# A change to a kernel

A Trainium2 kernel in raw Bass for eight cores. Each change is traced through the code before it is run; then its result is given, and at the end why.

## The inputs

From the reference program:

~~~python
kernel_name = 'mk_seq_preln_d1_jaxref_1024_8fc87c'
def setup_inputs(seed: int = 0):
    np.random.seed(seed)
    _w = jnp.asarray
    def _L0_attn_setup():
        import jax, jax.numpy as jnp
        import numpy as np
        import math
        N_HEADS, D_HEAD, D_MODEL = (16, 64, 1024)
        B, S = (4, 2048)
        NEG_MASK = -100000.0
        key = jax.random.key(seed)
        ks = jax.random.split(key, 9)
        bound = math.sqrt(6.0 / (D_MODEL + D_HEAD))
        def w(k):
            return jax.random.uniform(k, (N_HEADS, D_MODEL, D_HEAD), jnp.float32, -bound, bound)
        return {'x': jax.random.normal(ks[0], (B, S, D_MODEL), jnp.float32), 'Q_w': w(ks[1]), 'Q_b': jnp.zeros((N_HEADS, D_HEAD), jnp.float32), 'K_w': w(ks[2]), 'K_b': jnp.zeros((N_HEADS, D_HEAD), jnp.float32), 'V_w': w(ks[3]), 'V_b': jnp.zeros((N_HEADS, D_HEAD), jnp.float32), 'O_w': jax.random.uniform(ks[4], (N_HEADS, D_HEAD, D_MODEL), jnp.float32, -bound, bound), 'O_b': jnp.zeros((D_MODEL,), jnp.float32)}
    _L0_attn_in = _L0_attn_setup()
    def _L0_ffn_setup():
        import jax, jax.numpy as jnp
        import numpy as np
        B, S, D_MODEL, D_HIDDEN = (4, 2048, 1024, 4096)
        def act_quant(x):
            scale = 127.0 / jnp.clip(jnp.max(jnp.abs(x), axis=-1, keepdims=True), 1e-05)
            return jnp.clip(jnp.round(x * scale), -128, 127) / scale
        def weight_quant(w):
            scale = 1.0 / jnp.clip(jnp.mean(jnp.abs(w)), 1e-05)
            return jnp.clip(jnp.round(w * scale), -1, 1) / scale
        def bit_linear(x, w):
            xq = x + jax.lax.stop_gradient(act_quant(x) - x)
            wq = w + jax.lax.stop_gradient(weight_quant(w) - w)
            return jnp.einsum('bsd,hd->bsh', xq, wq)
        def depthwise_conv1d(x_bcl, w, b):
            y = jax.lax.conv_general_dilated(x_bcl, w, window_strides=(1,), padding=[(1, 1)], dimension_numbers=('NCH', 'OIH', 'NCH'), feature_group_count=x_bcl.shape[1])
            return y + b[None, :, None]
        key = jax.random.key(seed)
        ks = jax.random.split(key, 5)
        lim1 = 1.0 / np.sqrt(D_MODEL)
        lim2 = 1.0 / np.sqrt(D_HIDDEN)
        limc = 1.0 / np.sqrt(3.0)
        return {'x': jax.random.normal(ks[0], (B, S, D_MODEL), dtype=jnp.float32), 'w1': jax.random.uniform(ks[1], (D_HIDDEN, D_MODEL), jnp.float32, -lim1, lim1), 'conv_w': jax.random.uniform(ks[2], (D_HIDDEN, 1, 3), jnp.float32, -limc, limc), 'conv_b': jax.random.uniform(ks[3], (D_HIDDEN,), jnp.float32, -limc, limc), 'w2': jax.random.uniform(ks[4], (D_MODEL, D_HIDDEN), jnp.float32, -lim2, lim2)}
    _L0_ffn_in = _L0_ffn_setup()
    _d = {
        "L0_attn_x": _L0_attn_in["x"],
        "L0_attn_Q_w": _L0_attn_in["Q_w"],
        "L0_attn_Q_b": _L0_attn_in["Q_b"],
        "L0_attn_K_w": _L0_attn_in["K_w"],
        "L0_attn_K_b": _L0_attn_in["K_b"],
        "L0_attn_V_w": _L0_attn_in["V_w"],
        "L0_attn_V_b": _L0_attn_in["V_b"],
        "L0_attn_O_w": _L0_attn_in["O_w"],
        "L0_attn_O_b": _L0_attn_in["O_b"],
        "L0_ffn_w1": _L0_ffn_in["w1"],
        "L0_ffn_conv_w": _L0_ffn_in["conv_w"],
        "L0_ffn_conv_b": _L0_ffn_in["conv_b"],
        "L0_ffn_w2": _L0_ffn_in["w2"],
    }
    _x0 = _d["L0_attn_x"]
    _d["L0_attn_x"] = jax.random.normal(jax.random.fold_in(jax.random.key(seed), 1), (16, 2048, 1024), dtype=_x0.dtype)
    del _x0
    return _d
~~~

## The kernel

This version passes the check below. Parts that the changes do not touch are left out, as marked.

~~~python
import contextlib
import numpy as np
import concourse.bass as bass
import concourse.mybir as mybir
from concourse.bass_utils import run_bass_kernel_spmd
F32 = mybir.dt.float32
BF16 = mybir.dt.bfloat16
F8 = mybir.dt.float8e4
AF = mybir.ActivationFunctionType
ALU = mybir.AluOpType
AX = mybir.AxisListType
MAGIC = float(np.float32(3 * 2.0 ** 22))
D = 1024
# ... lines 14 to 16 left out
EPS = 1e-5
def build_program(nseq, S):
    NP = S // 512
    NT = S // 128
    nc = bass.Bass("TRN2", target_bir_lowering=False)
    def din(name, shape, dt=F32):
        return nc.dram_tensor(name, shape, dt, kind="ExternalInput").ap()
    t_x = din("x", [nseq, S, D])
    t_wq4 = din("wq4", [4, 128, 8192])
    t_qb = din("qbias", [128, 8])
    t_kb = din("kbias", [128, 8])
# ... lines 28 to 34 stand in the diff
    t_tri = din("trimask", [128, 128], BF16)
# ... lines 36 to 41 stand in the diff
        return es.enter_context(nc.semaphore(name))
    def sb(name, shape, dt):
        return es.enter_context(nc.sbuf_tensor(name, shape, dt))
    ident_bf = sb("c_idb", [128, 128], BF16)
    ident_f32 = sb("c_idf", [128, 128], F32)
    trimask = sb("c_tri", [128, 128], BF16)
    ones8s = sb("c_o8", [128, 64], BF16)
    ones128 = sb("c_on", [128, 128], F32)
    pasum = sb("c_pa", [128, 66], F32)
    qb_t = sb("c_qb", [128, 8], F32)
# ... lines 52 to 58 stand in the diff
    sw2_bc = sb("c_s2", [128, 1], F32)
    mw2_bc = sb("c_m2", [128, 1], F32)
    magic_bc = sb("c_mg", [128, 1], F32)
    mhalf = sb("c_mh", [128, 2], F32)
    nmagic_bc = sb("c_nmg", [128, 1], F32)
    const_in = sem("const_in")
    const_cast = sem("const_cast")
    with nc.Block() as blk:
        @blk.sync
        def _(sync):
            sync.dma_start(out=ident_bf[:, :], in_=t_idb[:, :]).then_inc(const_in, 16)
            sync.dma_start(out=ident_f32[:, :], in_=t_idf[:, :]).then_inc(const_in, 16)
            sync.dma_start(out=trimask[:, :], in_=t_tri[:, :]).then_inc(const_in, 16)
# ... lines 72 to 80 stand in the diff
            gpsimd.dma_start(out=ob_b[:, :], in_=t_ob.broadcast_to([128, D])).then_inc(const_cast, 16)
            gpsimd.wait_ge(const_cast, 32)
        @blk.vector
        def _(vector):
            vector.memset(ones128[:, :], 1.0)
# ... lines 86 to 94 stand in the diff
    a_var = sem("a_var")
    a_pow = sem("a_pow")
    a_norm = sem("a_norm")
    u_mm = sem("u_mm")
    u_ev = sem("u_ev")
    b_sq = sem("b_sq")
# ... lines 101 to 109 left out
    w_absload = [sem("w_absload0"), sem("w_absload1")]
    w_abs = sem("w_abs")
    g_sum = sem("g_sum")
    g_scale = sem("g_scale")
    q_load = [sem("q_load0"), sem("q_load1")]
    q_mul = sem("q_mul")
    q_clip = sem("q_clip")
    q_done = sem("q_done")
    q_store = [sem("q_store0"), sem("q_store1")]
# ... lines 119 to 126 stand in the diff
        if s == 0 and c == 2:
            us.append(("ws", 0))
# ... lines 129 to 135 left out
    class Schedule:
        def __init__(self, s):
# ... lines 138 to 158 left out
            for p in range(NP):
                n = 32 * (p + 1)
                if p < NP - 1:
# ... lines 162 to 167 stand in the diff
                for j in range(n):
# ... lines 169 to 191 left out
            for p in range(NP - 2):
                n = 32 * (p + 1)
                lo = max(self.end[("tp", 4 * p + 7)], step_no[(p, 0, 0)] + 1) + 1
# ... lines 195 to 216 stand in the diff
        c0 = s * NP
        with contextlib.ExitStack() as st:
            def alloc(name, shape, dt):
                return st.enter_context(nc.sbuf_tensor(f"{name}{s}", shape, dt))
            Q_sb = alloc("a_Q", [128, 8 * S], BF16)
# ... lines 222 to 233 stand in the diff
            zrec = alloc("b_zr", [128, 8], F32)
# ... lines 235 to 243 stand in the diff
            AVps = st.enter_context(nc.psum_tensor(f"b_av{s}", [128, 1024], F32))
            Fps = [st.enter_context(nc.psum_tensor(f"b_f{k}_{s}", [128, 512], F32)) for k in range(2)]
# ... lines 246 to 254 left out
            def mmn(u):
                return m_base[s] + sc.mm_no[u] + 1
# ... lines 257 to 259 left out
            def _(sync):
# ... lines 261 to 279 left out
                if s == 0:
                    for k in range(8):
# ... lines 282 to 298 stand in the diff
                    for k in range(4):
# ... lines 300 to 304 left out
                for r in range(2 * NP):
                    if s == 0 and r == 2:
                        for k in range(2):
# ... lines 308 to 320 stand in the diff
                            gpsimd.wait_ge(g_scale, i // 32 + 1)
                        gpsimd.wait_ge(q_load[i % 2], 16 * (i // 2 + 1))
                        gpsimd.tensor_scalar(qi, qi, sw[:, 0:1], MAGIC,
                                             ALU.mult, ALU.add).then_inc(q_mul, 1)
# ... lines 325 to 334 left out
            def _(tensor):
                def unit(u, a, b):
# ... lines 337 to 341 left out
                    for k in range(a, b):
# ... lines 343 to 352 left out
                                tensor.wait_ge(u_ev, ev(("tp", 4 * u[1] + 3)))
# ... lines 354 to 382 left out
                        elif kind == "o":
                            if k == 0:
                                tensor.wait_ge(u_ev, ev(("at", u[1] // 4, 7)))
                                tensor.wait_ge(a_oload, 16 * (s + 1))
# ... lines 387 to 392 stand in the diff
                                               start=True, stop=True)
                    if b == SIZE[kind] and kind not in ("qb", "kb"):
                        mm.then_inc(u_mm, 1)
# ... lines 396 to 446 left out
            def _(scalar):
# ... lines 448 to 465 left out
                def root(c):
                    scalar.wait_ge(b_prod, c0 + c + 1)
                    scalar.activation(smf[0:8, 4:5], smf[0:8, 3:4], AF.Sqrt).then_inc(b_sqrt, 1)
                def loads_at(slot):
# ... lines 470 to 477 left out
                    for n in sc.sums[slot]:
                        if n < 32:
# ... lines 480 to 492 stand in the diff
                    if hp == 0 and kc == 0:
                        scalar.wait_ge(u_ev, ev(("cb", p)))
# ... lines 495 to 508 left out
            def _(vector):
                def n_stats(c, b, i):
                    u, h = 4 * c + 2 * b + i // 2, i % 2
                    if h == 0:
                        vector.wait_ge(a_xload[u % 2], ld(u, False))
                    vector.bn_stats(bns[:, (b * 4 + i) * 6:(b * 4 + i + 1) * 6],
                                    xt[:, (u % 2) * D + h * 512:(u % 2) * D + (h + 1) * 512]).then_inc(a_stat, 1)
# ... lines 516 to 536 left out
                def n_norm(u):
                    b, i = (u % 4) // 2, u % 2
                    if u >= 2:
                        vector.wait_ge(u_mm, mmn(("tp", u - 2)))
                    vector.tensor_scalar(xh[:, i * D:(i + 1) * D], xt[:, i * D:(i + 1) * D],
                                         mv[:, b * 4 + 2 * i:b * 4 + 2 * i + 1],
                                         nst[:, b * 8 + 6 + i:b * 8 + 7 + i],
                                         ALU.subtract, ALU.mult).then_inc(a_norm, 1)
# ... lines 545 to 565 left out
                def evacuate(u):
# ... lines 567 to 620 left out
                    elif kind == "o":
                        h = u[2]
                        x0 = (u[1] % 2) * D + h * 512
                        vector.wait_ge(b_xob, s * NT + u[1] + 1)
                        if s == 0 and u[1] == 0 and h == 0:
# ... lines 626 to 637 stand in the diff
                            ti = 0 if u[0] == "qb" else 1
# ... lines 639 to 672 left out
                for i in range(NSTEP):
# ... lines 674 to 676 left out
# ... lines 677 to 682 stand in the diff
                            vector.reduce_sum(pasum[:, n:n + 1], wst[:, (n % 2) * D:(n % 2 + 1) * D],
# ... lines 684 to 724 stand in the diff
        if t + 2 < T:
            m_order += [("tp", 2 * t + 4), ("tp", 2 * t + 5), ("g", t + 2)]
    m_no = {e: n for n, e in enumerate(m_order)}
    MN = len(m_order)
    def w2_at(k):
        m = k - 32 - LAG
# ... lines 731 to 737 stand in the diff
        r0 = s * MN
        with contextlib.ExitStack() as st:
            def alloc(name, shape, dt):
                return st.enter_context(nc.sbuf_tensor(f"{name}{s}", shape, dt))
            hps = [st.enter_context(nc.psum_tensor(f"c_hp{k}_{s}", [128, 512], F32)) for k in range(3)]
# ... lines 743 to 750 stand in the diff
# ... lines 751 to 769 left out
            def mr(e):
# ... lines 771 to 779 stand in the diff
                                   ).then_inc(f_w2load[c], 16)
                for i in range(4 * T):
                    t, b = divmod(i, 4)
                    sync.wait_ge(f_fin, s * 4 * T + i + 1)
# ... lines 784 to 786 left out
                for b in range(4):
                    sync.wait_ge(f_out[b], 16 * T * (s + 1))
            @blk.gpsimd
            def _(gpsimd):
# ... lines 791 to 805 stand in the diff
            def _(tensor):
                def shared(e):
                    if r0 + m_no[e] > 0:
                        tensor.wait_ge(m_read, r0 + m_no[e])
                def norm_tp(u):
                    tensor.wait_ge(d_round, u0 + u + 1)
                    shared(("tp", u))
                    for c in range(8):
                        tp = tensor.transpose(mpb16[:, c * 128:(c + 1) * 128],
                                              cxm[:, (u % 2) * D + c * 128:(u % 2) * D + (c + 1) * 128],
                                              ident_bf[:, :])
                    tp.then_inc(d_tp, 1)
                def norm_g(j):
                    tensor.wait_ge(d_gdiag, j0 + j + 1)
                    shared(("g", j))
                    tensor.matmul(mps[:, 0:256], ones128[:, :], gdg[:, :],
# ... lines 822 to 833 stand in the diff
                                           xq[t % 4][:, fc * 258:(fc + 1) * 258],
                                           start=(fc == 0), stop=(fc == 7))
                    mm.then_inc(f_w1mm, 1)
# ... lines 837 to 844 stand in the diff
                                           Hr[:, (k % 4) * 258 + jj:(k % 4) * 258 + jj + 256],
                                           start=(jj == 0), stop=(jj == 2))
                    mm.then_inc(f_conv, 1)
# ... lines 848 to 862 left out
                def chain_a(t):
# ... lines 864 to 868 left out
                    tp.then_inc(f_ctp, 1)
                def chain_b(t):
                    tensor.wait_ge(f_s2, j0 + t + 1)
# ... lines 872 to 881 stand in the diff
# ... lines 882 to 899 left out
            def _(scalar):
                def silu(k):
                    scalar.wait_ge(f_conv, k0 + k + 1)
                    if k >= HB:
                        scalar.wait_ge(f_hmul, (k0 + k - HB) // 2 + 1)
                    sl = (k % HB) * 256
                    scalar.activation(Hb2[:, sl:sl + 256], hps[k % 3][:, 0:256], AF.Silu,
                                      bias=cb_t[:, k % 32:k % 32 + 1]).then_inc(f_silu, 1)
                def magic(j, i):
                    scalar.wait_ge(d_scale, j0 + j + 1)
                    scalar.activation(cxt[:, i * D:(i + 1) * D], cxt[:, i * D:(i + 1) * D],
                                      AF.Identity, scale=nst[:, 14 + i:15 + i],
                                      bias=magic_bc[:, 0:1]).then_inc(d_magic, 1)
# ... lines 913 to 927 stand in the diff
# ... lines 928 to 934 left out
            def _(vector):
                def n_stats(j, i):
                    u, h = 2 * j + i // 2, i % 2
                    vector.bn_stats(bns[:, i * 6:(i + 1) * 6],
                                    x2[:, u * D + h * 512:u * D + (h + 1) * 512]).then_inc(d_stat, 1)
                def n_rstd(j):
                    vector.wait_ge(d_stat, 4 * (j0 + j + 1))
                    for i in range(2):
                        vector.bn_aggr(mv[:, 2 * i:2 * i + 2], bns[:, i * 12:(i + 1) * 12])
                    vector.drain()
                    vector.tensor_scalar_add(
                        nst.rearrange("p (a b) -> p a b", a=1)[:, :, 0:2],
                        mv.rearrange("p (i two) -> p two i", two=2)[:, 1:2, :], EPS
                    ).then_inc(d_var, 1)
                def n_newton(j):
                    vector.wait_ge(d_pow, j0 + j + 1)
                    vector.tensor_mul(nst[:, 4:6], nst[:, 2:4], nst[:, 2:4])
                    vector.drain()
                    vector.tensor_mul(nst[:, 4:6], nst[:, 4:6], nst[:, 0:2])
                    vector.drain()
                    vector.tensor_scalar(nst[:, 4:6], nst[:, 4:6], -0.5, 1.5, ALU.mult, ALU.add)
                    vector.drain()
                    vector.tensor_mul(nst[:, 6:8], nst[:, 2:4], nst[:, 4:6])
                    vector.drain()
                def n_norm(j, i):
                    u = 2 * j + i
                    if u >= 2:
                        vector.wait_ge(d_round, u0 + u - 1)
                    vector.tensor_scalar(cxt[:, i * D:(i + 1) * D], x2[:, u * D:(u + 1) * D],
                                         mv[:, 2 * i:2 * i + 1], nst[:, 6 + i:7 + i],
                                         ALU.subtract, ALU.mult).then_inc(d_norm, 1)
                def n_amax(j, i):
                    vector.wait_ge(d_norm, u0 + 2 * j + i + 1)
                    vector.reduce_max(nst[:, 8 + i:9 + i], cxt[:, i * D:(i + 1) * D],
                                      axis=AX.X, apply_absolute_value=True)
                def n_scale(j):
# ... lines 971 to 976 left out
                    vector.drain()
# ... lines 978 to 992 stand in the diff
                    if i == 0 and j > 0:
                        vector.tensor_copy(col(j - 1, 257, 258), src[:, :, 0:1])
                    if i == 1 and j + 1 < T:
# ... lines 996 to 1019 stand in the diff
                                      G1[t % 4][:, :]).then_inc(f_h, 1)
# ... lines 1021 to 1074 left out
                def final(t, b):
                    v, h = divmod(b, 2)
                    u = 2 * t + v
                    if j0 + t > 0:
                        vector.wait_ge(f_out[b], 16 * (j0 + t))
                    vector.wait_ge(f_w2mm, k0 + (t + 1) * 32)
                    vector.scalar_tensor_tensor(
                        obuf[:, b * 512:(b + 1) * 512], ops[:, b * 512:(b + 1) * 512],
# ... lines 1083 to 1101 stand in the diff
                    if fin_t >= 0:
# ... lines 1103 to 1122 left out
                    if j < T:
# ... lines 1124 to 1140 left out
                        if hc == 27 and j == T - 1:
# ... lines 1142 to 1150 stand in the diff
_CACHE = {}
# ... lines 1152 to 1156 left out
def kernel(L0_attn_x, L0_attn_Q_w, L0_attn_Q_b, L0_attn_K_w, L0_attn_K_b,
# ... lines 1158 to 1161 left out
    B, S, _ = x.shape
# ... lines 1163 to 1169 left out
    asf = lambda a: np.ascontiguousarray(np.asarray(a, dtype=np.float32))
    q4 = [asf(w).transpose(1, 0, 2).reshape(8, 128, 8, 128).transpose(1, 2, 0, 3).reshape(128, 8 * D)
          for w in (L0_attn_Q_w, L0_attn_K_w)]
    q4.append(asf(L0_attn_V_w).transpose(1, 0, 2).reshape(8, 128, 2, 512).transpose(1, 2, 0, 3).reshape(128, 8 * D))
# ... lines 1174 to 1179 stand in the diff
        "qbias": np.ascontiguousarray(asf(L0_attn_Q_b).reshape(8, 128).T),
# ... lines 1181 to 1187 stand in the diff
        "trimask": tri,
# ... lines 1189 to 1199 left out
~~~

## The check

Each version is built for the chip and then run in the instruction-level simulator with its race detector on. The run must end, and the outputs must be finite and agree with the reference within bounds. A version can fail by a data race, a semaphore race, a deadlock, NaN or inf, wrong values, a read of memory that it has not written, or a refusal by the build. The simulator fills memory that was never written with NaN and refuses most reads of bytes that still belong to an earlier tile.

## Change 1, to the kernel above

~~~diff
--- before.py
+++ after.py
@@ -28,7 +28,7 @@
     t_vb = din("vbias", [1, D])
     t_ob = din("obias", [1, D])
     t_w12 = din("w12", [64, 128, D])
-    t_cw = din("cw", [128, 96])
+    t_cdg = din("cdiag", [128, 96 * 128])
     t_cb = din("cb", [128, 32])
     t_idb = din("ident_bf", [128, 128], BF16)
     t_idf = din("ident_f32", [128, 128])
@@ -36,6 +36,7 @@
     t_o8 = din("ones8s", [128, 64], BF16)
     t_out = nc.dram_tensor("out", [nseq, S, D], F32, kind="ExternalOutput").ap()
     t_wb = nc.dram_tensor("wb_s", [4, 128, 8192], BF16, kind="Internal").ap()
+    t_dgb = nc.dram_tensor("dgb_s", [128, 96 * 128], BF16, kind="Internal").ap()
     t_w12q = nc.dram_tensor("w12q_s", [8, 128, 8, D], F8, kind="Internal").ap()
     es = contextlib.ExitStack()
     def sem(name):
@@ -52,7 +53,6 @@
     kb_t = sb("c_kb", [128, 8], F32)
     vb_b = sb("c_vb", [128, D], BF16)
     ob_b = sb("c_ob", [128, D], BF16)
-    cw_t = sb("c_cw", [128, 96], F32)
     cb_t = sb("c_cb", [128, 32], F32)
     sw1_bc = sb("c_s1", [128, 1], F32)
     mw1_bc = sb("c_m1", [128, 1], F32)
@@ -72,9 +72,8 @@
             sync.dma_start(out=ones8s[:, :], in_=t_o8[:, :]).then_inc(const_in, 16)
             sync.dma_start(out=qb_t[:, :], in_=t_qb[:, :]).then_inc(const_in, 16)
             sync.dma_start(out=kb_t[:, :], in_=t_kb[:, :]).then_inc(const_in, 16)
-            sync.dma_start(out=cw_t[:, :], in_=t_cw[:, :]).then_inc(const_in, 16)
             sync.dma_start(out=cb_t[:, :], in_=t_cb[:, :]).then_inc(const_in, 16)
-            sync.wait_ge(const_in, 128)
+            sync.wait_ge(const_in, 112)
         @blk.gpsimd
         def _(gpsimd):
             gpsimd.dma_start(out=vb_b[:, :], in_=t_vb.broadcast_to([128, D])).then_inc(const_cast, 16)
@@ -86,9 +85,39 @@
             vector.memset(magic_bc[:, :], MAGIC)
             vector.memset(mhalf[:, :], -0.5)
             vector.memset(nmagic_bc[:, :], -MAGIC)
+    d_stat = sem("d_stat")
+    d_var = sem("d_var")
+    d_pow = sem("d_pow")
+    d_norm = sem("d_norm")
+    d_scale = sem("d_scale")
+    d_magic = sem("d_magic")
+    d_round = sem("d_round")
+    d_tp = sem("d_tp")
+    d_gdiag = sem("d_gdiag")
+    d_gbc = sem("d_gbc")
+    m_read = sem("m_read")
+    f_w1load = [sem(f"f_w1load{k}") for k in range(8)]
+    f_w2load = [sem(f"f_w2load{k}") for k in range(2)]
+    f_dgload = [sem(f"f_dgload{k}") for k in range(8)]
+    f_w1mm = sem("f_w1mm")
+    f_h = sem("f_h")
+    f_conv = sem("f_conv")
+    f_silu = sem("f_silu")
+    f_mx = sem("f_mx")
+    f_max = sem("f_max")
+    f_ctp = sem("f_ctp")
+    f_s2 = sem("f_s2")
+    f_s2bc = sem("f_s2bc")
+    f_hmul = sem("f_hmul")
+    f_hq = sem("f_hq")
+    f_w2mm = sem("f_w2mm")
+    f_fin = sem("f_fin")
+    f_out = [sem(f"f_out{k}") for k in range(4)]
+    T = S // 256
     a_wload_of = [[sem(f"a_wload{r}_{k}") for k in range(8)] for r in range(nseq)]
     a_wstore = sem("a_wstore")
     a_ocast = sem("a_ocast")
+    a_dcast = sem("a_dcast")
     a_oload = sem("a_oload")
     a_xload = [sem("a_xload0"), sem("a_xload1")]
     a_stat = sem("a_stat")
@@ -119,8 +148,8 @@
     steps = [(p, hp, kc) for p in range(NP) for hp in range(8) for kc in range(4 * (p + 1))]
     step_no = {e: i for i, e in enumerate(steps)}
     NSTEP = len(steps)
-    SIZE = {"tp": 8, "q": 8, "k": 8, "v": 8, "qb": 8, "kb": 8, "cb": 1, "at": 4, "o": 8, "ws": 1}
-    COST = {"tp": 0.3, "at": 0.3, "cb": 0.5, "ws": 0.5}
+    SIZE = {"tp": 8, "q": 8, "k": 8, "v": 8, "qb": 8, "kb": 8, "cb": 1, "at": 4, "o": 8, "ws": 1, "nt": 8, "ng": 1}
+    COST = {"tp": 0.3, "at": 0.3, "cb": 0.5, "ws": 0.5, "nt": 0.3, "ng": 2.0}
     def chunk_units(c, s):
         us = [("tp", 4 * c + j) for j in range(4)]
         us += [("q", c, oc) for oc in range(8)] + [("k", c, oc) for oc in range(8)]
@@ -162,6 +191,8 @@
                     queue = chunk_units(p + 1, s)
                 else:
                     queue = [("o", u, h) for u in range(4 * p) for h in range(2)]
+                    for j in range(2):
+                        queue[16 + 6 * j:16 + 6 * j] = [("nt", 2 * j), ("nt", 2 * j + 1), ("ng", j)]
                 total = sum(SIZE[u[0]] * COST.get(u[0], 1.0) for u in queue) + 8 * 4 * 0.3
                 rate = (total - 16) / (n - 4 if p < NP - 1 else n)
                 credit = 0.0
@@ -195,22 +226,29 @@
                 hi = step_no[(p, 0, 0)] + n * 7 // 10
                 for k in range(14):
                     self.norm[lo + (hi - lo) * k // 13].append((p + 2, k))
+            self.norm2 = [[] for _ in range(NSTEP + 2)]
+            for j in range(2):
+                lo = self.end[("o", 2 * j + 1, 1)] + 1
+                if j == 1:
+                    lo = max(lo, self.first[("nt", 0)] - 6)
+                hi = self.first[("nt", 2 * j)]
+                for k in range(11):
+                    self.norm2[lo + (hi - lo) * k // 11].append((j, k))
             self.sums = [[] for _ in range(NSTEP + 2)]
             if s == 0:
                 s1, s2 = step_no[(1, 0, 0)] + 1, step_no[(2, 0, 0)] + 1
-                self.sums[0] += [0, 1, 2, 3]
                 for k in range(16):
-                    self.sums[1 + 2 * k].append(4 + k)
-                for k in range(12):
-                    self.sums[s1 + 2 * k].append(20 + k)
-                for k in range(8):
-                    self.sums[s1 + 34 + 3 * k].append(32 + k)
-                for k in range(24):
-                    self.sums[s2 + 3 * k].append(40 + k)
+                    self.sums[1 + 2 * k].append(k)
+                    self.sums[s1 + 15 * k // 8].append(16 + k)
+                for k in range(6):
+                    self.sums[s1 + 44 + 3 * k].append(32 + k)
+                for k in range(26):
+                    self.sums[s2 + 3 * k].append(38 + k)
+                assert self.end[("ws", 0)] < s1 + 50 and self.end[("ws", 1)] > s2 + 75
     sched = [Schedule(s) for s in range(nseq)]
     u_base = [sum(len(sched[r].no) for r in range(s)) for s in range(nseq)]
     m_base = [sum(len(sched[r].mm_no) for r in range(s)) for s in range(nseq)]
-    def stage_attn(s, x2):
+    def stage_attn(s, x2, xqr, G1r):
         sc = sched[s]
         e0 = s * NSTEP
         g0 = s * NP * 8
@@ -222,12 +260,9 @@
             K_sb = alloc("a_K", [128, 8 * S], BF16)
             V_sb = alloc("a_V", [128, NT * NH * 65], BF16)
             VOW = alloc("a_vo", [128, 8192], BF16)
-            xhat = alloc("a_xh", [128, 4096], BF16)
             xt = alloc("a_xt", [128, 2 * D], F32)
-            xh = alloc("a_xm", [128, 2 * D], BF16)
             ptil = alloc("b_pt", [128, 4 * 1024], BF16)
             atok = alloc("b_at", [128, 2 * 512], BF16)
-            qsq = alloc("b_sq", [128, 4 * 512], BF16)
             Cbias = alloc("b_cb", [128, 16], F32)
             smf = alloc("b_sm", [128, 8], F32)
             diag8 = alloc("b_d8", [128, 8], F32)
@@ -235,9 +270,14 @@
             bns = alloc("a_bn", [128, 48], F32)
             mv = alloc("a_mv", [128, 8], F32)
             nst = alloc("a_ns", [128, 16], F32)
-            wst = qst = qout = None
+            xhat = xqr[:, 0:4096]
+            qsq = xqr[:, 2 * 2064:2 * 2064 + 2048]
+            xh = xqr[:, 3 * 2064:3 * 2064 + 2048]
+            gdg = xqr[:, 3 * 2064:3 * 2064 + 512].bitcast(F32)
+            n2s = alloc("c_n2", [128, 56], F32)
+            wst = alloc("q_ws", [128, 2 * D], F32)
+            qst = qout = None
             if s == 0:
-                wst = alloc("q_ws", [128, 2 * D], F32)
                 qst = alloc("q_st", [128, 2 * D], F32)
                 qout = alloc("q_ou", [128, 2 * D], F8)
             Lps = st.enter_context(nc.psum_tensor(f"b_lp{s}", [128, 2048], F32))
@@ -282,17 +322,23 @@
                         sync.wait_ge(a_wload[k], 16)
                     for i4, W in ((0, QW), (1, KW), (2, VOW)):
                         sync.dma_start(out=t_wb[i4], in_=W[:, :]).then_inc(a_wstore, 16)
-                    for i in range(66):
-                        if i >= 2:
-                            sync.wait_ge(q_done, i - 1)
-                            sync.dma_start(out=t_w12q[(i - 2) // 8, :, (i - 2) % 8],
-                                           in_=qout[:, (i % 2) * D:(i % 2 + 1) * D]
-                                           ).then_inc(q_store[i % 2], 16)
-                        if i < 64:
+                    for i in range(2):
+                        sync.dma_start(out=qst[:, i * D:(i + 1) * D], in_=t_w12[i]).then_inc(q_load[i], 16)
+                    for i in range(64):
+                        n = 34 + i
+                        if n < 64:
+                            sync.wait_ge(w_abs, n - 1)
+                            sync.dma_start(out=wst[:, (n % 2) * D:(n % 2 + 1) * D],
+                                           in_=t_w12[n]).then_inc(w_absload[n % 2], 16)
+                        sync.wait_ge(q_done, i + 1)
+                        sync.dma_start(out=t_w12q[i // 8, :, i % 8],
+                                       in_=qout[:, (i % 2) * D:(i % 2 + 1) * D]).then_inc(q_store[i % 2], 16)
+                        if i + 2 < 64:
                             sync.dma_start(out=qst[:, (i % 2) * D:(i % 2 + 1) * D],
-                                           in_=t_w12[i]).then_inc(q_load[i % 2], 16)
+                                           in_=t_w12[i + 2]).then_inc(q_load[i % 2], 16)
                     sync.wait_ge(q_store[0], 16 * 32)
                     sync.wait_ge(q_store[1], 16 * 32)
+                    sync.wait_ge(a_dcast, 16)
             @blk.gpsimd
             def _(gpsimd):
                 if s == 0:
@@ -308,13 +354,26 @@
                             gpsimd.dma_start(out=VOW[:, k * 4096:(k + 1) * 4096],
                                              in_=t_wq4[2, :, k * 4096:(k + 1) * 4096]
                                              ).then_inc(a_wload[6 + k], 16)
+                    if s == 0 and r == 5:
                         gpsimd.dma_start(out=t_wb[3], in_=t_wq4[3]).then_inc(a_ocast, 16)
+                        gpsimd.dma_start(out=t_dgb, in_=t_cdg).then_inc(a_dcast, 16)
                     gpsimd.wait_ge(a_var, s * 2 * NP + r + 1)
                     b = (r % 2) * 8
                     gpsimd.tensor_tensor(nst[:, b + 2:b + 4], nst[:, b:b + 2], mhalf[:, 0:2],
                                          ALU.pow).then_inc(a_pow, 1)
+                def root2(j):
+                    gpsimd.wait_ge(d_var, s * T + j + 1)
+                    gpsimd.tensor_tensor(n2s[:, 26:28], n2s[:, 24:26], mhalf[:, 0:2],
+                                         ALU.pow).then_inc(d_pow, 1)
+                if s == 1:
+                    root2(0)
+                    root2(1)
                 if s == 0:
                     for i in range(64):
+                        if i == 40:
+                            root2(0)
+                        if i == 44:
+                            root2(1)
                         sw = sw1_bc if i < 32 else sw2_bc
                         qi = qst[:, (i % 2) * D:(i % 2 + 1) * D]
                         if i % 32 == 0:
@@ -387,6 +446,15 @@
                             mm = tensor.matmul(F[:, :], Q_sb[:, k * S + u[1] * 128:k * S + (u[1] + 1) * 128],
                                                VOW[:, k * 1024 + u[2] * 512:k * 1024 + (u[2] + 1) * 512],
                                                start=(k == 0), stop=last)
+                        elif kind == "nt":
+                            if k == 0:
+                                tensor.wait_ge(d_round, s * NT + u[1] + 1)
+                            mm = tensor.transpose(Fb[:, k * 128:(k + 1) * 128],
+                                                  Q_sb[:, k * S + u[1] * 128:k * S + (u[1] + 1) * 128],
+                                                  ident_bf[:, :])
+                        elif kind == "ng":
+                            tensor.wait_ge(d_gdiag, s * T + u[1] + 1)
+                            mm = tensor.matmul(F[:, 0:256], ones128[:, :], gdg[:, :], start=True, stop=True)
                         else:
                             tensor.wait_ge(g_sum, u[1] + 1)
                             mm = tensor.matmul(F[:, 0:1], ones128[:, :], pasum[:, 64 + u[1]:65 + u[1]],
@@ -480,13 +548,12 @@
                             scalar.wait_ge(w_absload[n % 2], 16 * (n // 2 + 1))
                             w = wst[:, (n % 2) * D:(n % 2 + 1) * D]
                             scalar.activation(w, w, AF.Abs, accum_out=pasum[:, n:n + 1]).then_inc(w_abs, 1)
-                        if n + 2 < 64:
                             sum_load(n + 2)
+                loads_at(0)
+                root(0)
                 if s == 0:
                     sum_load(0)
                     sum_load(1)
-                loads_at(0)
-                root(0)
                 for i in range(NSTEP):
                     p, hp, kc = steps[i]
                     o = max(kc - 4 * p, 0) * 128
@@ -626,12 +693,99 @@
                             vector.wait_ge(a_wstore, 48)
                         vector.tensor_tensor(x2[:, u[1] * D + h * 512:u[1] * D + (h + 1) * 512],
                                              xt[:, x0:x0 + 512], F[:, :], ALU.add).then_inc(u_ev, 1)
+                    elif kind == "nt":
+                        j, i = divmod(u[1], 2)
+                        src = Fb.rearrange("p (c t) -> p c t", c=8)
+                        def col(jj, a, b):
+                            return xqr[:, jj * 2064:(jj + 1) * 2064].rearrange("p (c t) -> p c t", c=8)[:, :, a:b]
+                        if i == 0 and j > 0:
+                            vector.tensor_copy(col(j - 1, 257, 258), src[:, :, 0:1])
+                        if i == 1:
+                            vector.tensor_copy(col(j + 1, 0, 1), src[:, :, 127:128])
+                        vector.tensor_copy(col(j, 1 + i * 128, 129 + i * 128), src).then_inc(u_ev, 1)
+                    elif kind == "ng":
+                        j = u[1]
+                        if j > 0:
+                            vector.tensor_copy(G1r[:, j * 258 - 1:j * 258], F[:, 0:1])
+                        vector.tensor_copy(G1r[:, (j + 1) * 258:(j + 1) * 258 + 1], F[:, 255:256])
+                        vector.tensor_copy(G1r[:, j * 258 + 1:j * 258 + 257], F[:, 0:256]).then_inc(u_ev, 1)
                     else:
                         mw, sw = ((mw1_bc, sw1_bc), (mw2_bc, sw2_bc))[u[1]]
                         vector.tensor_scalar(mw[:, :], F[:, 0:1], 1.0 / (HID * D), 1e-5,
                                              ALU.mult, ALU.max).then_inc(u_ev, 1)
                         vector.drain()
                         vector.reciprocal(sw[:, :], mw[:, :]).then_inc(g_scale, 1)
+                def norm2_part(j, k):
+                    bn2, ve, ro, tt, rs = n2s[:, 0:24], n2s[:, 24:26], n2s[:, 26:28], n2s[:, 28:30], n2s[:, 30:32]
+                    mv2, am, iv, sc2, gg = n2s[:, 32:36], n2s[:, 36:38], n2s[:, 38:40], n2s[:, 40:42], n2s[:, 42:44]
+                    t0 = s * NT + 2 * j
+                    if k < 2:
+                        u = 2 * j + k
+                        if k == 0 and j > 0:
+                            vector.wait_ge(d_gdiag, s * T + j)
+                        for h in range(2):
+                            vector.bn_stats(bn2[:, (2 * k + h) * 6:(2 * k + h + 1) * 6],
+                                            x2[:, u * D + h * 512:u * D + (h + 1) * 512]).then_inc(d_stat, 1)
+                    elif k == 2:
+                        vector.wait_ge(d_stat, 4 * (s * T + j + 1))
+                        for i in range(2):
+                            vector.bn_aggr(mv2[:, 2 * i:2 * i + 2], bn2[:, i * 12:(i + 1) * 12])
+                        vector.drain()
+                        vector.tensor_scalar_add(
+                            n2s.rearrange("p (a b) -> p a b", a=1)[:, :, 24:26],
+                            mv2.rearrange("p (i two) -> p two i", two=2)[:, 1:2, :], EPS).then_inc(d_var, 1)
+                    elif k == 3:
+                        vector.wait_ge(d_pow, s * T + j + 1)
+                        vector.tensor_mul(tt, ro, ro)
+                        vector.drain()
+                        vector.tensor_mul(tt, tt, ve)
+                        vector.drain()
+                        vector.tensor_scalar(tt, tt, -0.5, 1.5, ALU.mult, ALU.add)
+                        vector.drain()
+                        vector.tensor_mul(rs, ro, tt)
+                        vector.drain()
+                    elif k < 6:
+                        i = k - 4
+                        if j > 0:
+                            vector.wait_ge(d_round, t0 - 1 + i)
+                        vector.tensor_scalar(wst[:, i * D:(i + 1) * D], x2[:, (2 * j + i) * D:(2 * j + i + 1) * D],
+                                             mv2[:, 2 * i:2 * i + 1], rs[:, i:i + 1],
+                                             ALU.subtract, ALU.mult).then_inc(d_norm, 1)
+                    elif k < 8:
+                        i = k - 6
+                        vector.wait_ge(d_norm, t0 + i + 1)
+                        vector.reduce_max(am[:, i:i + 1], wst[:, i * D:(i + 1) * D],
+                                          axis=AX.X, apply_absolute_value=True)
+                    elif k == 8:
+                        vector.drain()
+                        vector.tensor_scalar_max(am, am, 1e-5)
+                        vector.drain()
+                        vector.reciprocal(iv, am)
+                        vector.tensor_scalar(gg, am, mw1_bc[:, 0:1], 1.0 / 127.0, ALU.mult, ALU.mult)
+                        vector.drain()
+                        vector.tensor_single_scalar(sc2, iv, 127.0, ALU.mult)
+                        vector.drain()
+                        if j == 0:
+                            vector.wait_ge(u_mm, mmn(("tp", NT - 1)))
+                        else:
+                            vector.wait_ge(u_mm, mmn(("ng", j - 1)))
+                        for i in range(2):
+                            dg = vector.tensor_single_scalar(gdg[:, i * 128:(i + 1) * 128], ident_f32[:, :],
+                                                             gg[:, i:i + 1], ALU.mult)
+                        dg.then_inc(d_gdiag, 1)
+                    elif k == 9:
+                        for i in range(2):
+                            vector.tensor_scalar(wst[:, i * D:(i + 1) * D], wst[:, i * D:(i + 1) * D],
+                                                 sc2[:, i:i + 1], MAGIC, ALU.mult, ALU.add).then_inc(d_magic, 1)
+                    else:
+                        for i in range(2):
+                            u = 2 * j + i
+                            vector.wait_ge(d_magic, t0 + i + 1)
+                            vector.wait_ge(u_mm, mmn(("o", u, 1)))
+                            vector.tensor_single_scalar(
+                                Q_sb.rearrange("p (c t) -> p c t", c=8)[:, :, u * 128:(u + 1) * 128],
+                                wst[:, i * D:(i + 1) * D].rearrange("p (c t) -> p c t", c=8),
+                                -MAGIC, ALU.add).then_inc(d_round, 1)
                 def slot_units(slot):
                     for u, a, b in sc.slots[slot]:
                         if u[0] in ("qb", "kb"):
@@ -677,6 +831,11 @@
                     slot_units(i + 1)
                     for c, k in sc.norm[i + 1]:
                         norm_part(c, k)
+                    for j, k in sc.norm2[i + 1]:
+                        if (j, k) == (0, 0):
+                            vector.memset(xqr[:, 0:2064].rearrange("p (c t) -> p c t", c=8)[:, :, 0:1], 0.0)
+                            vector.memset(G1r[:, 0:1], 0.0)
+                        norm2_part(j, k)
                     for n in sc.sums[i + 1]:
                         if n >= 32:
                             vector.wait_ge(w_absload[n % 2], 16 * (n // 2 + 1))
@@ -684,41 +843,10 @@
                                               axis=AX.X, apply_absolute_value=True).then_inc(w_abs, 1)
                 normalise(NP * 8 - 1)
                 slot_units(NSTEP + 1)
-    d_stat = sem("d_stat")
-    d_var = sem("d_var")
-    d_pow = sem("d_pow")
-    d_norm = sem("d_norm")
-    d_scale = sem("d_scale")
-    d_magic = sem("d_magic")
-    d_round = sem("d_round")
-    d_tp = sem("d_tp")
-    d_gdiag = sem("d_gdiag")
-    d_gbc = sem("d_gbc")
-    m_read = sem("m_read")
-    f_w1load = [sem(f"f_w1load{k}") for k in range(4)]
-    f_w2load = [sem(f"f_w2load{k}") for k in range(2)]
-    f_dg = sem("f_dg")
-    f_w1mm = sem("f_w1mm")
-    f_h = sem("f_h")
-    f_conv = sem("f_conv")
-    f_silu = sem("f_silu")
-    f_mx = sem("f_mx")
-    f_max = sem("f_max")
-    f_ctp = sem("f_ctp")
-    f_s2 = sem("f_s2")
-    f_s2bc = sem("f_s2bc")
-    f_hmul = sem("f_hmul")
-    f_hq = sem("f_hq")
-    f_w2mm = sem("f_w2mm")
-    f_fin = sem("f_fin")
-    f_out = [sem(f"f_out{k}") for k in range(4)]
-    T = S // 256
     KS = T * 32
     LAG = 7
     HB = 44
     m_order = []
-    for j in range(2):
-        m_order += [("tp", 2 * j), ("tp", 2 * j + 1), ("g", j)]
     for t in range(T + 1):
         if t > 0:
             m_order += [("ca", t - 1), ("cb", t - 1)]
@@ -731,7 +859,7 @@
         if m % 32 == 0 or not 0 <= m < KS:
             return []
         return [m - 1, m] if m % 32 == 1 else [m]
-    def stage_ffn(s, x2):
+    def stage_ffn(s, x2, xqr, G1r):
         k0 = s * KS
         j0 = s * T
         u0 = s * NT
@@ -743,8 +871,8 @@
             ops = st.enter_context(nc.psum_tensor(f"c_op{s}", [128, 2048], F32))
             mps = st.enter_context(nc.psum_tensor(f"c_mp{s}", [128, 512], F32))
             mpb16 = mps[:, :].bitcast(BF16)
-            xq = [alloc(f"c_xq{k}_", [128, 8 * 258], BF16) for k in range(4)]
-            G1 = [alloc(f"c_g1{k}_", [128, 258], F32) for k in range(4)]
+            xq = [xqr[:, k * 2064:(k + 1) * 2064] for k in range(4)]
+            G1 = [G1r[:, k * 258:(k + 1) * 258] for k in range(4)]
             w1r = alloc("c_w1r", [128, 32 * 1024], F8)
             w2r = alloc("c_w2r", [128, 32 * 1024], F8)
             dgb = alloc("c_dg", [128, 32 * 384], BF16)
@@ -771,9 +899,11 @@
                 return r0 + m_no[e] + 1
             @blk.sync
             def _(sync):
-                for c in range(4):
-                    sync.dma_start(out=w1r[:, c * 8192:(c + 1) * 8192].rearrange("p (l m) -> p l m", l=8),
-                                   in_=t_w12q[c]).then_inc(f_w1load[c], 16)
+                for c in range(8):
+                    sync.dma_start(out=w1r[:, c * 4096:(c + 1) * 4096].rearrange("p (l m) -> p l m", l=4),
+                                   in_=t_w12q[c // 2, :, (c % 2) * 4:(c % 2 + 1) * 4]).then_inc(f_w1load[c], 16)
+                    sync.dma_start(out=dgb[:, c * 1536:(c + 1) * 1536],
+                                   in_=t_dgb[:, c * 1536:(c + 1) * 1536]).then_inc(f_dgload[c], 16)
                 for c in range(2):
                     sync.dma_start(out=w2r[:, c * 16384:(c + 1) * 16384].rearrange("p (c l m) -> p c l m", c=2, l=8),
                                    in_=t_w12q[4 + 2 * c:6 + 2 * c].rearrange("c p l m -> p c l m")
@@ -791,15 +921,6 @@
                 def root(j):
                     gpsimd.wait_ge(d_var, j0 + j + 1)
                     gpsimd.tensor_tensor(nst[:, 2:4], nst[:, 0:2], mhalf[:, 0:2], ALU.pow).then_inc(d_pow, 1)
-                root(0)
-                for hc in range(32):
-                    if hc == 4:
-                        root(1)
-                    for jj in range(3):
-                        dg = gpsimd.tensor_single_scalar(
-                            dgb[:, hc * 384 + jj * 128:hc * 384 + (jj + 1) * 128], ident_f32[:, :],
-                            cw_t[:, jj * 32 + hc:jj * 32 + hc + 1], ALU.mult)
-                    dg.then_inc(f_dg, 1)
                 for j in range(2, T):
                     root(j)
             @blk.tensor
@@ -822,12 +943,12 @@
                                   start=True, stop=True).then_inc(d_gbc, 1)
                 def w1_chunk(k):
                     t, hc = divmod(k, 32)
-                    if hc == 0:
+                    if hc == 0 and t > 0:
                         tensor.wait_ge(m_read, mr(("g", min(t + 1, T - 1))))
                     if k >= 3:
                         tensor.wait_ge(f_silu, k0 + k - 2)
-                    if t == 0 and hc % 8 == 0:
-                        tensor.wait_ge(f_w1load[hc // 8], 16 * (s + 1))
+                    if t == 0 and hc % 4 == 0:
+                        tensor.wait_ge(f_w1load[hc // 4], 16 * (s + 1))
                     for fc in range(8):
                         mm = tensor.matmul(hps[k % 3][:, 0:258],
                                            w1r[:, hc * 1024 + fc * 128:hc * 1024 + (fc + 1) * 128],
@@ -837,8 +958,8 @@
                 def conv(k):
                     hc = k % 32
                     tensor.wait_ge(f_h, k0 + k + 1)
-                    if k < 32:
-                        tensor.wait_ge(f_dg, s * 32 + k + 1)
+                    if k < 32 and hc % 4 == 0:
+                        tensor.wait_ge(f_dgload[hc // 4], 16 * (s + 1))
                     for jj in range(3):
                         mm = tensor.matmul(hps[k % 3][:, 0:256],
                                            dgb[:, hc * 384 + jj * 128:hc * 384 + (jj + 1) * 128],
@@ -872,10 +993,6 @@
                     shared(("cb", t))
                     tensor.matmul(mps[:, 0:256], ones128[:, :], sdg[:, :],
                                   start=True, stop=True).then_inc(f_s2bc, 1)
-                for j in range(2):
-                    norm_tp(2 * j)
-                    norm_tp(2 * j + 1)
-                    norm_g(j)
                 for k in range(KS + 32 + LAG):
                     t, hc = divmod(k, 32)
                     if k < KS:
@@ -913,15 +1030,10 @@
                 def rnd(j, i):
                     u = 2 * j + i
                     scalar.wait_ge(d_magic, u0 + u + 1)
-                    if u >= 2:
-                        scalar.wait_ge(d_tp, u0 + u - 1)
+                    if u >= 6:
+                        scalar.wait_ge(d_tp, s * (NT - 4) + u - 5)
                     scalar.activation(cxm[:, i * D:(i + 1) * D], cxt[:, i * D:(i + 1) * D],
                                       AF.Identity, bias=nmagic_bc[:, 0:1]).then_inc(d_round, 1)
-                for j in range(2):
-                    magic(j, 0)
-                    magic(j, 1)
-                    rnd(j, 0)
-                    rnd(j, 1)
                 for k in range(KS + 1):
                     t, hc = divmod(k, 32)
                     if k > 0:
@@ -978,15 +1090,15 @@
                     vector.tensor_single_scalar(nst[:, 14:16], nst[:, 12:14], 127.0,
                                                 ALU.mult).then_inc(d_scale, 1)
                 def n_gdiag(j):
-                    if j > 0:
-                        vector.wait_ge(d_gbc, j0 + j)
+                    if j > 2:
+                        vector.wait_ge(d_gbc, s * (T - 2) + j - 2)
                     for i in range(2):
                         dg = vector.tensor_single_scalar(gdg[:, i * 128:(i + 1) * 128], ident_f32[:, :],
                                                          nst[:, 16 + i:17 + i], ALU.mult)
                     dg.then_inc(d_gdiag, 1)
                 def n_evac(u):
                     j, i = divmod(u, 2)
-                    vector.wait_ge(d_tp, u0 + u + 1)
+                    vector.wait_ge(d_tp, s * (NT - 4) + u - 3)
                     src = mpb16.rearrange("p (c t) -> p c t", c=8)
                     def col(jj, a, b):
                         return xq[jj % 4].rearrange("p (c t) -> p c t", c=8)[:, :, a:b]
@@ -996,24 +1108,15 @@
                         vector.tensor_copy(col(j + 1, 0, 1), src[:, :, 127:128])
                     vector.tensor_copy(col(j, 1 + i * 128, 129 + i * 128), src).then_inc(m_read, 1)
                 def n_gcopy(j):
-                    vector.wait_ge(d_gbc, j0 + j + 1)
+                    vector.wait_ge(d_gbc, s * (T - 2) + j - 1)
                     if j > 0:
                         vector.tensor_copy(G1[(j - 1) % 4][:, 257:258], mps[:, 0:1])
                     if j + 1 < T:
                         vector.tensor_copy(G1[(j + 1) % 4][:, 0:1], mps[:, 255:256])
                     vector.tensor_copy(G1[j % 4][:, 1:257], mps[:, 0:256]).then_inc(m_read, 1)
-                def norm_ready(j):
-                    n_rstd(j)
-                    n_newton(j)
-                    n_norm(j, 0)
-                    n_norm(j, 1)
-                    n_amax(j, 0)
-                    n_amax(j, 1)
-                    n_scale(j)
-                    n_gdiag(j)
                 def evac(k):
                     t = k // 32
-                    if k % 32 == 0:
+                    if k % 32 == 0 and t > 0:
                         vector.wait_ge(m_read, mr(("g", min(t + 1, T - 1))))
                     vector.wait_ge(f_w1mm, k0 + k + 1)
                     vector.tensor_mul(Hr[:, (k % 4) * 258:(k % 4 + 1) * 258], hps[k % 3][:, 0:258],
@@ -1083,19 +1186,6 @@
                         g2b[:, (t % 2) * 2 + v:(t % 2) * 2 + v + 1],
                         x2[:, u * D + h * 512:u * D + (h + 1) * 512],
                         ALU.mult, ALU.add).then_inc(f_fin, 1)
-                vector.memset(xq[0].rearrange("p (c t) -> p c t", c=8)[:, :, 0:1], 0.0)
-                vector.memset(G1[0][:, 0:1], 0.0)
-                for j in range(2):
-                    for i in range(4):
-                        n_stats(j, i)
-                    if j == 1:
-                        n_evac(0)
-                        n_evac(1)
-                        n_gcopy(0)
-                    norm_ready(j)
-                n_evac(2)
-                n_evac(3)
-                n_gcopy(1)
                 for k in range(KS + 32 + LAG + 1):
                     t, hc = divmod(k, 32)
                     fin_t = (k - 32 - LAG - 32) // 32 if (k - 32 - LAG) % 32 == 0 and k >= 64 + LAG else -1
@@ -1142,9 +1232,11 @@
                             vector.memset(xq[(T - 1) % 4].rearrange("p (c t) -> p c t", c=8)[:, :, 257:258], 0.0)
                             vector.memset(G1[(T - 1) % 4][:, 257:258], 0.0)
     for s in range(nseq):
-        with nc.sbuf_tensor(f"x2_{s}", [128, NT * D], BF16, side="right") as x2:
-            stage_attn(s, x2)
-            stage_ffn(s, x2)
+        with nc.sbuf_tensor(f"x2_{s}", [128, NT * D], BF16, side="right") as x2, \
+             nc.sbuf_tensor(f"xq_{s}", [128, 4 * 2064], BF16, side="right") as xqr, \
+             nc.sbuf_tensor(f"g1_{s}", [128, 4 * 258], F32, side="right") as G1r:
+            stage_attn(s, x2, xqr, G1r)
+            stage_ffn(s, x2, xqr, G1r)
     es.close()
     nc.finalize()
     return nc
@@ -1174,6 +1266,9 @@
     q4.append(asf(L0_attn_O_w).reshape(8, 128, D).transpose(1, 0, 2).reshape(128, 8 * D))
     w1r = asf(L0_ffn_w1).reshape(32, 128, 8, 128).transpose(0, 3, 2, 1).reshape(32, 128, D)
     w2r = asf(L0_ffn_w2).T.reshape(32, 128, D)
+    cdg = np.zeros((128, 32, 3, 128), np.float32)
+    lane = np.arange(128)
+    cdg[lane, :, :, lane] = asf(L0_ffn_conv_w).reshape(32, 128, 3).transpose(1, 0, 2)
     common = {
         "wq4": np.ascontiguousarray(np.stack(q4)),
         "w12": np.ascontiguousarray(np.concatenate([w1r, w2r])),
@@ -1181,7 +1276,7 @@
         "kbias": np.ascontiguousarray(asf(L0_attn_K_b).reshape(8, 128).T),
         "vbias": asf(L0_attn_V_b).reshape(1, D),
         "obias": asf(L0_attn_O_b).reshape(1, D),
-        "cw": np.ascontiguousarray(asf(L0_ffn_conv_w).reshape(32, 128, 3).transpose(1, 2, 0).reshape(128, 96)),
+        "cdiag": cdg.reshape(128, 96 * 128),
         "cb": np.ascontiguousarray(asf(L0_ffn_conv_b).reshape(32, 128).T),
         "ident_bf": np.eye(128, dtype=ml_dtypes.bfloat16),
         "ident_f32": np.eye(128, dtype=np.float32),
~~~

### Trace

1. Hunks in order.
 - Inputs: `cw` becomes `cdiag` [128, 12288]; new DRAM `dgb_s`; `cw_t` goes; `const_in` wait 128 to 112.
 - The d_/f_ semaphores move up; `f_w1load` grows to 8; `f_dgload` (8) replaces `f_dg`; `a_dcast` is new.
 - Schedule: `nt`/`ng` units in the last p, a `norm2` list of 11 parts for j = 0, 1, new `sums` slots.
 - Attention buffers: `xhat`, `qsq`, `xh`, `gdg` become views of `xqr`; `n2s` is new; `wst` exists for every s.
 - sync load/quantise/store order; gpsimd `a_dcast` and `root2`; PE `nt`/`ng`; vector evacuations and `norm2_part`.
 - FFN: `m_order` loses its first six entries; xq/G1 are views; dgb comes by DMA; the prologues for j = 0, 1 leave PE, ACT, DVE and gpsimd; waits on `d_tp` and `d_gbc` are rebased.
 - Host: `cdg` built; `xq_`/`g1_` allocated on the right.

2. Constants. Seven sync DMAs remain (idb, idf, tri, o8, qb, kb, cb): 7*16 = 112, matching the wait.

3. Space, attention s = 0, bytes per partition. x2, Q, K at 32768 each and V 33280 give 131584. VOW 16384, xqr 16512, G1r 4128: 168608. Constants 6248: 174856. xt 8192, ptil 8192, atok 2048: 193288. Small tiles 448 and n2s 224: 193960. wst 8192, qst 8192, qout 2048: 212392. The Trainium skill gives about 208 KiB usable, 212992. It fits by a few hundred bytes, fewer if small tiles pad to 32. QW and KW are defined in left-out lines. If they had storage of their own, the earlier kernel would already exceed the limit, so they must be views.

4. Does `xqr` get overwritten while its old views are read? `xhat` is 0:4096, `qsq` 4128:6176, `xh` 6192:8240, `gdg` 6192:6704. The memset and j = 0 evacuation hit `xhat`. The norm2 parts lie in the last p, after the q, k, v units of chunk NP-1, each of which vector has evacuated after its matmul. `col(2, 0, 1)` falls inside `qsq`, whose last "cb" was also evacuated earlier. `gdg` over `xh` is covered by `vector.wait_ge(u_mm, mmn(("tp", NT - 1)))`.

5. Is `dgb` written before conv reads it? gpsimd casts `t_cdg` into `t_dgb` with `a_dcast`; sync ends block s = 0 on `wait_ge(a_dcast, 16)`. FFN sync loads 8 pieces of 1536 columns, 12288 = 32*384, and conv waits `f_dgload[hc // 4]` for 16*(s+1) at each fourth hc. The host layout (lane, hc, jj, 128) matches `hc * 384 + jj * 128`. This is closed.

6. Weight sums. Scalar now calls `sum_load(n + 2)` only for n < 32, so it issues 2..33; sync issues 34..63, each after `w_abs >= n - 1`, when sum n-2 has left that half of `wst`. Sum 34 needs only the load at i = 0, before any store. Sum 35 needs `q_done` 1, which needs `g_scale` 1; the assertion `self.end[("ws", 0)] < s1 + 50` places ws 0 before sum 34's slot (s1+44+6). Sum 63 needs `q_done` 29, below 32, so no dependency on ws 1. No cycle here.

7. Norm2 parts, s = 0, j = 0. `d_stat` rises by 4 and the wait is 4. `d_var` 1 releases `root2(0)`, giving `d_pow` 1. `d_norm` 1, 2; `d_magic` 1, 2; `d_round` 1, 2. PE `nt` 0 waits `d_round >= 1`, `ng` 0 waits `d_gdiag >= 1`. For j = 1 the `wst` halves wait `d_round` 1 and 2. Dependent vector operations have drains between them (`am`, `iv`, `sc2`, `gg`, `tt`, `rs`). gpsimd reaches `root2(0)` at i = 40, after ws 1, which lies in p = 2, before these slots. The Q_sb writes wait for `o` of the same u.

8. After attention s = 0 the counts are `d_stat` 8, `d_var` 2, `d_pow` 2, `d_norm` 4, `d_magic` 4, `d_round` 4, `d_gdiag` 2. What about `d_scale`? Part k == 8 ends its scale with `vector.tensor_single_scalar(sc2, iv, 127.0, ALU.mult)`, with no `then_inc`. No added line increments `d_scale`, so it is 0.

9. FFN waits on these. `d_tp` and `d_gbc` were rebased: `s * (NT - 4) + u - 3` gives 1 for u = 4, and `s * (T - 2) + j - 1` gives 1 for j = 2. `m_read` follows the shortened `m_order`. For `d_scale` the reader is unchanged: `scalar.wait_ge(d_scale, j0 + j + 1)` in `magic`.

10. Run j = 2, s = 0. Vector n_norm(2, 0) waits `d_round >= 3` and n_norm(2, 1) waits 4; both hold. `n_scale(2)` makes `d_scale` 1, since the prologue's `norm_ready(0)` and `norm_ready(1)` were removed. Scalar `magic(2, 0)` needs 3.

11. Could later tiles supply the other two? `n_scale(3)` comes after n_norm(3, 0), u = 6, which waits `d_round >= 5`. `d_round` stands at 4, and its fifth increment is `rnd(2, 0)`, which waits `d_magic >= 5`, produced by `magic(2, 0)`. That is a closed cycle. The main-loop call sites are left out, but any call order keeps it: `magic` must run for j = 2 to 7 since `norm_tp` waits `d_round`.

12. Effect on PE: at k = 32, t = 1, `w1_chunk` waits `m_read` for ("g", 2), which needs `d_tp` for u = 4, hence `d_round` 5. PE stops too, and vector `evac(32)` with it. No engine can move.

13. Remaining places. The G1r columns 257 and 258 for the j = 0, 1 borders are right. PE `nt` writes bf16 into `Fb` in pairs at unit step, which the Trainium skill accepts for a transpose. The s = 1 `root2` calls follow its pow loop.

14. Weighing. Races and space closed as far as printed lines allow. The `d_scale` shortfall of two is certain on every schedule, first met in the FFN of sequence 0 at tile pair 2. The forecast is a hang.

Verdict before the run: it deadlocks (chance of passing: 3 in 100).

### Result

The version deadlocked.

~~~text
DeadlockException: Deadlock detected!
simulate(): machine quiescent with 5 timeline(s) still parked — deadlock:
  Core 0: ACT waits for DVE, DVE waits for PE, PE waits for ACT.
  Core 0: ACT is stuck at I-13676 (EventSemaphore, just before kernel.py:1027): d_scale (Sem106) is 1 and must be >= 3. DVE I-14745 (TensorScalarPtr, kernel.py:1090) would add 1, but comes 205 instructions after I-14540, where DVE is stuck; 10 more instructions would add to it.
  Core 0: DVE is stuck at I-14540 (EventSemaphore, just before kernel.py:1122): f_w1mm (Sem131) is 23 and must be >= 24. PE I-9095 (Matmult, kernel.py:953) would add 1, but comes 8 instructions after I-9087, where PE is stuck; 488 more instructions would add to it.
  Core 0: PE is stuck at I-9087 (EventSemaphore, just before kernel.py:953): f_silu (Sem134) is 20 and must be >= 21. ACT I-13679 (Activation, kernel.py:1023) would add 1, but comes 3 instructions after I-13676, where ACT is stuck; 491 more instructions would add to it.
  Core 0: PL is stuck at I-8771 (EventSemaphore, just before kernel.py:923): d_var (Sem103) is 3 and must be >= 4. DVE I-14687 (TensorScalarPtr, kernel.py:1057) would add 1, but comes 147 instructions after I-14540, where DVE is stuck; 12 more instructions would add to it.
  Core 0: SP is stuck at I-8699 (EventSemaphore, just before kernel.py:915): f_fin (Sem143) is 0 and must be >= 1. DVE I-14887 (TensorScalarPtr, kernel.py:1184) would add 1, but comes 347 instructions after I-14540, where DVE is stuck; 63 more instructions would add to it.
~~~

## Trying a fix

Steps 8 to 10 found it: `d_scale (Sem106) is 1 and must be >= 3` is ACT in `magic(2, 0)`, two counts short. The repair rebases that wait as `d_tp` and `d_gbc` were, since only FFN tiles 2 to T - 1 still increment `d_scale`.

~~~diff
--- before.py
+++ after.py
@@ -1024,5 +1024,5 @@
                                       bias=cb_t[:, k % 32:k % 32 + 1]).then_inc(f_silu, 1)
                 def magic(j, i):
-                    scalar.wait_ge(d_scale, j0 + j + 1)
+                    scalar.wait_ge(d_scale, s * (T - 2) + j - 1)
                     scalar.activation(cxt[:, i * D:(i + 1) * D], cxt[:, i * D:(i + 1) * D],
                                       AF.Identity, scale=nst[:, 14 + i:15 + i],
~~~

For s = 0, j = 2 the wait becomes 1, which `n_scale(2)` supplies; sequence 0 ends at 6 and sequence 1 starts at 7. The other d_ semaphores either count attention's two tile pairs or are already rebased. No space changes. The risk is a fault further on, in the later FFN tiles or in sequence 1, which the hang kept from running; the printed counts there agree. Chance of passing: 84 in 100.

The patched version passed the check.

The pass confirms that the rebased wait, with six increments per sequence, ends the hang and that no second fault that the check finds stood behind it; the version was not run on a chip. The patch cures the fault and gives up nothing of the change. A `then_inc(d_scale, 1)` on the `sc2` line of part `k == 8` is another place, untested. The call sites for tile pairs 2 to T - 1 are left out, but the first run's message bears the count out: 1 made, 1 next and 10 more are twelve, six per sequence.

## Why change 1 failed

A wait's target must be reachable with increments that are still issued and do not themselves depend on that wait; the rule comes from the code. Before the change, `norm_ready(0)` and `norm_ready(1)` ran `n_scale` in the FFN prologue, so `j0 + j + 1` matched its own tile pair. A chip would very likely hang too (not run), since the Trainium skill's page on debugging hangs names unsatisfiable semaphore waits as a cause.

The trace in hindsight. The forecast was right, and steps 8 to 10 decided it.

Step 12 names the wrong place. The `m_read` wait at k = 32 is in the code, but no engine reaches it, so "PE stops too, and vector `evac(32)` with it" is false there. PE stops at k = 23 in `w1_chunk`, on `f_silu`, and DVE in `evac(23)`.

Step 11's cycle through `d_round` >= 5 holds in the code, but the run parks earlier, through `f_w1mm` and `f_silu`.

Steps 3, 6 and 7 rest partly on left-out lines: the place of `QW` and `KW`, and that ws 1 "lies in p = 2". The patched version's pass settles the doubts on space and, in the simulator, those on `xqr` overlap and sum order.

To carry over. When a change moves the first iterations of a loop to another stage, recount every semaphore those iterations incremented and check each absolute wait target on it, since rebasing some and missing one can starve its reader.
